# A change to a kernel

A Trainium2 kernel in raw Bass. Each change is traced through the code before it is run; then its result is given, and at the end why.

## The inputs

From the reference program:

~~~python
kernel_name = 'mk_lm_tower_d2_tok_ids256_r4_93718d'
~~~

The reference program's inputs, by name, type and shape:

~~~text
x: int32 [32, 512]
L0_tok_freq_bands: float32 [32]
L0_tok_w1: float32 [64, 128]
L0_tok_b1: float32 [128]
L0_tok_gamma: float32 [128]
L0_tok_beta: float32 [128]
L0_tok_w2: float32 [128, 64]
L0_tok_b2: float32 [64]
L0_attn_w_qkv: float32 [64, 192]
L0_attn_b_qkv: float32 [192]
L0_attn_w_proj: float32 [64, 64]
L0_attn_b_proj: float32 [64]
L0_ffn_router_w: float32 [8, 64]
L0_ffn_w1: float32 [8, 64, 64]
L0_ffn_b1: float32 [8, 64]
L0_ffn_w2: float32 [8, 64, 64]
L0_ffn_b2: float32 [8, 64]
L1_attn_Wqkv: float32 [64, 192]
L1_attn_bqkv: float32 [192]
L1_ffn_Wr: float32 [64, 8]
L1_ffn_br: float32 [8]
L1_ffn_W1: float32 [8, 64, 64]
L1_ffn_b1: float32 [8, 64]
L1_ffn_g1: float32 [8, 64]
L1_ffn_be1: float32 [8, 64]
L1_ffn_m1: float32 [8, 64]
L1_ffn_v1: float32 [8, 64]
L1_ffn_W2: float32 [8, 64, 64]
L1_ffn_b2: float32 [8, 64]
L1_ffn_g2: float32 [8, 64]
L1_ffn_be2: float32 [8, 64]
L1_ffn_m2: float32 [8, 64]
L1_ffn_v2: float32 [8, 64]
L1_ffn_Wo: float32 [8, 64, 64]
L1_ffn_bo: float32 [8, 64]
~~~

## The kernel

This version passes the check below. Parts that the changes do not touch are left out, as marked.

~~~python
from contextlib import ExitStack
import numpy as np
import concourse.bass as bass
from concourse import mybir
F32 = mybir.dt.float32
F32R = mybir.dt.float32r
BF16 = mybir.dt.bfloat16
I32 = mybir.dt.int32
ALU = mybir.AluOpType
ACT = mybir.ActivationFunctionType
AX = mybir.AxisListType.X
NB, T, D = 32, 512, 64
NP = NB // 2
HID = 2 * D
NF = D // 2
# ... lines 16 to 21 stand in the diff
QT = 32
NT = TG // QT
WIN = 64
LN_EPS = 1e-5
BN_EPS = 1e-3
NEG = -1.0e30
ALPHA = 0.99
# ... lines 29 to 35 stand in the diff
for _name, _n in CONST_PARTS:
    CONST_AT[_name] = (_at, _n)
# ... lines 38 to 40 left out
def constants():
# ... lines 42 to 50 left out
    step = np.float32(2.0 * np.pi / T)
    shift = (step * np.arange(T, dtype=np.float32)[None, :]) * np.arange(NF, dtype=np.float32)[:, None]
    shift = shift.astype(np.float64)
    c["shift"] = np.concatenate([np.cos(shift), np.sin(shift)] * 2, 0)
    k, q = np.arange(128)[:, None], np.arange(128)[None, :]
# ... lines 56 to 69 stand in the diff
    c["vmask"] = v
    c["rank"] = np.broadcast_to(np.arange(NE, 0, -1), (128, NE))
# ... lines 72 to 78 left out
    return np.ascontiguousarray(np.concatenate([c[n] for n, _ in CONST_PARTS], 1).astype(np.float32))
class Buffers:
    pass
def allocate(nc, ctx):
    s = Buffers()
    def sb(name, shape, dt=F32):
        return ctx.enter_context(nc.sbuf_tensor(name, shape, dt))
    s.const = sb("const", [128, CONST_COLS])
# ... lines 87 to 101 stand in the diff
    s.moe_w1 = sb("moe_w1", [128, NE, D])
    s.moe_w2 = sb("moe_w2", [128, EP, D])
# ... lines 104 to 107 left out
    s.f1_wr = sb("f1_wr", [128, 128])
# ... lines 109 to 112 left out
    s.f1_wdup = sb("f1_wdup", [128, EP, 2, D])
    s.f1_w = s.z[:, NP:NP + EP, :]
# ... lines 115 to 121 stand in the diff
        n = int(np.prod(shape))
# ... lines 123 to 129 stand in the diff
    s.eps = sb("eps", [128, 1])
    s.one = sb("one", [128, 1])
    s.cols = sb("cols", [128, COL_COUNT])
    return s
COLS = {n: i for i, n in enumerate([
# ... lines 135 to 140 left out
    COLS[_n] = COL_COUNT
    COL_COUNT += _w
def const(s, name, rows=128):
    at, n = CONST_AT[name]
    return s.const[0:rows, at:at + n]
def col(s, name, k=0):
    return s.cols[:, COLS[name] + k:COLS[name] + k + 1]
# ... lines 148 to 151 left out
def later_loads(s, a):
    experts = lambda t, e: t.rearrange("p (e d) -> p e d", e=e)
    loads = []
    for e2 in range(2):
        n = 64 * e2
        hf = slice(n, n + 64)
# ... lines 158 to 161 left out
        for name, key in [("f1_v1", "L1_ffn_v1"), ("f1_b1", "L1_ffn_b1"), ("f1_g1", "L1_ffn_g1"), ("f1_be1", "L1_ffn_be1"), ("f1_m1", "L1_ffn_m1")]:
            loads.append((s.cols[hf, COLS[name]:COLS[name] + NE], a[key].rearrange("e h -> h e")))
# ... lines 164 to 170 stand in the diff
        loads.append((s.moe_w1[hf, :, :], a["L0_ffn_w1"].rearrange("e d h -> d e h")))
        loads.append((s.f1_w1[hf, :, :], a["L1_ffn_W1"].rearrange("e d h -> d e h")))
        loads.append((s.a1_wqk[hf, :], a["L1_attn_Wqkv"][:, e2 * D:e2 * D + D]))
        for m, first in enumerate((2 * D, D)):
# ... lines 175 to 184 left out
        first = (2 * D, D)[e2]
# ... lines 186 to 188 left out
def prepare(nc, s, a):
    with ExitStack() as ctx:
        def sb(name, shape, dt=F32):
            return ctx.enter_context(nc.sbuf_tensor(name, shape, dt))
        def sem(name):
            return ctx.enter_context(nc.semaphore(name))
# ... lines 195 to 207 left out
        ps = [ctx.enter_context(nc.psum_tensor(f"prep_ps{n}", [128, 512], F32)) for n in range(5)]
        zeroed, x_loaded, const_loaded, w1_loaded = sem("zeroed"), sem("x_loaded"), sem("const_loaded"), sem("w1_loaded")
        other_loaded = sem("other_loaded")
        dve, act, pe = sem("prep_dve"), sem("prep_act"), sem("prep_pe")
# ... lines 212 to 214 left out
        w1_loads = [(w1m[0:NF, :], w1[0:NF, :]), (w1m[NF:NF + 1, :], a["L0_tok_b1"].rearrange("(p n) -> p n", p=1))]
        w1_loads += [(s.w1s[32 * n:32 * n + 32, :], w1[NF:D, :]) for n in range(4)]
# ... lines 217 to 223 stand in the diff
                nc.gpsimd.memset(t[:], 0.0).then_inc(zeroed, 1)
            pool.wait_ge(zeroed, len(cleared))
# ... lines 226 to 232 left out
        def _(sc):
            sc.dma_start(s.const[:, 0:FIRST_CONST], a["const"][:, 0:FIRST_CONST]).then_inc(const_loaded, 16)
# ... lines 235 to 257 left out
            nc.tensor.transpose(ps[3][0:NF, 0:NB], mag[:], const(s, "ident", NB)[:, 0:NB]).then_inc(pe, 1)
# ... lines 259 to 263 left out
            def step(ins):
                ins.then_inc(dve, 1)
                n[0] += 1
                ve.wait_ge(dve, n[0])
# ... lines 268 to 311 left out
def derive_weights(nc, s, step):
    p = nc.gpsimd
    def product(out, x, y, op=ALU.mult):
        step(p.tensor_tensor(out, x, y, op))
    def split(high, low, whole):
        step(p.tensor_copy(high, whole))
        product(low, whole, high.bitcast(F32), ALU.subtract)
# ... lines 319 to 324 left out
    for m, own in (("1", slice(0, NE)), ("2", slice(NE, NE + EP))):
# ... lines 326 to 329 left out
    product(s.bn_diag, const(s, "ident").unsqueeze(1).broadcast_to([128, EP, 128]), cols_of(s, "f1_g2").unsqueeze(2).broadcast_to([128, EP, 128]))
    for c in range(2):
# ... lines 332 to 342 stand in the diff
    product(s.raw_moe_b2, s.raw_moe_b2, b2_low)
# ... lines 344 to 349 left out
def done(n):
    return n + (1 + CREDITS)
def give_credits(eng, *semaphores):
    for sem in semaphores:
        eng.sem_inc(sem, CREDITS)
def row(t, n):
    return t[:, bass.ds(n, 1), :].rearrange("p a b -> p (a b)")
class Step:
    def __init__(self, turn, offset, unroll):
        self.turn, self.offset, self.unroll = turn, offset, unroll
        self.n = turn * unroll + offset
        self.k = offset % unroll
    def of(self, size):
        return self.turn * (self.unroll // size) + self.offset // size
def staggered(eng, count, unroll, *stages):
    most = max(lead for lead, _ in stages)
    for n in range(-most, 0):
        for lead, stage in stages:
# ... lines 368 to 376 left out
        for lead, stage in stages:
            if k + lead < last * unroll:
                stage(Step(turns, k + lead, unroll))
def unrolled(count, unroll, *stages):
    most = max(lead for lead, _ in stages)
    for n in range(-most, count):
        for lead, stage in stages:
            if 0 <= n + lead < count:
                stage(Step((n + lead) // unroll, (n + lead) % unroll, unroll))
def pool_copy(nc, s, out, in_):
    ones = s.one[:] if len(in_.shape) == 2 else s.one[:].unsqueeze(2)
    return nc.gpsimd.tensor_tensor(out, in_, ones.broadcast_to(in_.shape), ALU.mult)
def spectral_norm(nc, s, a):
    with ExitStack() as ctx:
        def sb(name, shape, dt=F32):
            return [ctx.enter_context(nc.sbuf_tensor(f"sn_{name}{k}", shape, dt)) for k in range(4)]
        def ps(name):
            return [ctx.enter_context(nc.psum_tensor(f"sn_{name}{k}", [128, T], F32)) for k in range(4)]
        def sem(name):
            return ctx.enter_context(nc.semaphore("sn_" + name))
        loads = later_loads(s, a)
# ... lines 398 to 461 left out
            def low(at):
                n, k = at.n, at.k
                ve.wait_ge(s_wh, done(n))
                ve.wait_ge(s_hid, done(n - 4))
                nc.vector.scalar_tensor_tensor(out=wl[k][:], in0=s.w1s[:], scalar=s.phase[:, bass.ds(n, 1)], in1=wh[k][:].bitcast(F32),
                                               op0=ALU.mult, op1=ALU.subtract).then_inc(s_wl, 1)
# ... lines 468 to 473 left out
def tokenizer_output(nc, s):
    with ExitStack() as ctx:
# ... lines 476 to 478 left out
        s_g, s_y, s_h, s_derived, s_last, s_scaled = [ctx.enter_context(nc.semaphore("to_" + x)) for x in ("g", "y", "h", "derived", "last", "scaled")]
        block = ctx.enter_context(nc.Block())
        @block.scalar
        def _(sc):
            give_credits(sc, s_g)
            def gelu(at):
                sc.wait_ge(s_y, done(at.n - 4))
                nc.scalar.activation(g[at.k][:], s.z[:, bass.ds(at.n * 2, 2), :], ACT.Gelu, scale=col(s, "gamma"),
                                     bias=col(s, "beta")).then_inc(s_g, 1)
# ... lines 488 to 491 left out
            def step(ins):
                ins.then_inc(s_derived, 1)
                n[0] += 1
                pool.wait_ge(s_derived, n[0])
            derive_weights(nc, s, step)
        @block.tensor
        def _(te):
            give_credits(te, s_y)
            def product(at):
                te.wait_ge(s_g, done(at.n))
                te.wait_ge(s_h, done(at.n - 4))
                nc.tensor.matmul(y[at.k][0:64, :], s.tok_w2[:], g[at.k][:, 0, :], start=True, stop=True)
                nc.tensor.matmul(y[at.k][64:128, :], s.tok_w2[:], g[at.k][:, 1, :], start=True, stop=True).then_inc(s_y, 1)
# ... lines 505 to 507 left out
            nc.tensor.matmul(p_scale[:], const(s, "mean128"), s.feat[:], start=True, stop=True).then_inc(s_last, 1)
        @block.vector
        def _(ve):
            give_credits(ve, s_h)
            def bias(at):
                ve.wait_ge(s_y, done(at.n))
                nc.vector.tensor_scalar(row(s.h, at.n), y[at.k][:], col(s, "tok_b2"), None, ALU.add).then_inc(s_h, 1)
            staggered(nc.vector, NP, 4, (0, bias))
            ve.wait_ge(s_last, 1)
            nc.vector.tensor_tensor(col(s, "a0_bp"), p_bias[:, 0:1], col(s, "a0_bp"), ALU.add)
            ve.wait_ge(s_last, 2)
            w2 = s.f1_w2[:].rearrange("p a b -> p (a b)")
            nc.vector.scalar_tensor_tensor(out=w2, in0=p_scale[:], scalar=float(HID), in1=w2, op0=ALU.mult, op1=ALU.mult)
# ... lines 521 to 530 stand in the diff
            return [ctx.enter_context(nc.sbuf_tensor(f"{tag}_{name}{k}", [128, T], F32)) for k in range(4)]
        sq, ln, rstd = sb("sq"), sb("ln"), sb("rstd")
        cen, var = [[ctx.enter_context(nc.psum_tensor(f"{tag}_{x}{k}", [128, T], F32)) for k in range(4)] for x in ("cen", "var")]
        s_cen, s_sq, s_var, s_ln, s_rstd, s_z, s_feat = [ctx.enter_context(nc.semaphore(f"{tag}_s_{x}"))
# ... lines 535 to 537 left out
        def _(te):
            give_credits(te, s_cen, s_var)
            def centre(at):
                te.wait_ge(s_z, done(at.n - 4))
                nc.tensor.matmul(cen[at.k][:], const(s, "center"), row(s.h, at.n), start=True, stop=True).then_inc(s_cen, 1)
# ... lines 543 to 548 left out
        def _(sc):
# ... lines 550 to 559 left out
            def root(at):
                sc.wait_ge(s_ln, done(at.n))
                sc.wait_ge(s_z, done(at.n - 4))
                nc.scalar.activation(rstd[at.k][:], ln[at.k][:], ACT.Exp, scale=-0.5).then_inc(s_rstd, 1)
            staggered(nc.scalar, NP, 4, (0, root), (1, logarithm), (3, squares))
        @block.vector
        def _(ve):
            give_credits(ve, s_z)
            def normalise(at):
                ve.wait_ge(s_rstd, done(at.n))
                nc.vector.tensor_tensor(row(s.z, at.n), cen[at.k][:], rstd[at.k][:], ALU.mult).then_inc(s_z, 1)
            staggered(nc.vector, NP, 4, (0, normalise))
# ... lines 572 to 586 stand in the diff
                    pool.wait_ge(s_z, done(at.n))
# ... lines 588 to 793 stand in the diff
            return [ctx.enter_context(nc.sbuf_tensor(f"me_{name}{k}", shape, dt)) for k in range(n)]
        def ps(name, shape, n=1):
            return [ctx.enter_context(nc.psum_tensor(f"me_{name}{k}", shape, F32)) for k in range(n)]
        PAIRS = 4
# ... lines 798 to 800 left out
        high, first_of, second_of, top, gap, w_best, w_next = [
            sb(x, [128, groups] + ([NE] if x == "high" else []), F32R if x == "high" else F32, n=1)[0]
# ... lines 803 to 806 left out
        p_1, p_c, p_y, p_t, p_r = ps("p1", [128, 2, T])[0], ps("pc", [128, 2, T])[0], ps("py", [128, T], 2), ps("pt", [128, T])[0], ps("pr", [128, T])[0]
# ... lines 808 to 810 left out
        s_zero, s_hz, s_t, s_ct, s_w1, s_c, s_g, s_gw, s_w2, s_h = [
            ctx.enter_context(nc.semaphore("me_" + x)) for x in ("zero", "hz", "t", "ct", "w1", "c", "g", "gw", "w2", "h")]
        block = ctx.enter_context(nc.Block())
        half = [slice(0, 64), slice(64, 128)]
# ... lines 815 to 824 left out
        def _(te):
            give_credits(te, s_t, s_w1, s_c, s_w2, s_rl, s_rt)
            def logits_of(at):
                c = at.of(16)
                if at.k == 0:
                    te.wait_ge(s_route, LINKS * c + (LINKS * (CREDITS - 1) + 1))
                    for j in range(PAIRS):
                        mm = nc.tensor.matmul(p_r[32 * j:32 * j + 32, :], s.moe_wr[:, 0:32], row(s.z, PAIRS * c + j), start=True, stop=True, skip_group_check=True)
# ... lines 833 to 836 left out
                        mm = nc.tensor.transpose(p_r[:, tile * 128:tile * 128 + 128], logits_t[:, tile * 128:tile * 128 + 128], const(s, "ident"))
# ... lines 838 to 893 left out
            def fetch(at):
                if at.k % 8 == 0:
                    sc.wait_ge(s_t, done(at.of(8)))
                    sc.wait_ge(s_c, done(at.n - 9))
                    nc.scalar.activation(ct[at.of(8) % 2][:], p_t[:], ACT.Copy).then_inc(s_ct, 1)
# ... lines 899 to 986 left out
        def sb(name, shape, n=2):
            return [ctx.enter_context(nc.sbuf_tensor(f"da_{name}{k}", shape, F32)) for k in range(n)]
        def ps(name, shape):
            return ctx.enter_context(nc.psum_tensor("da_" + name, shape, F32))
        swapped = sb("zswap", [128, T])
        q, kk, qd = sb("q", [128, T]), sb("k", [128, T]), sb("qd", [128, T - CHUNK])
        v, kd = sb("v", [128, 2, CHUNKS, D]), sb("kd", [128, 2, CHUNKS, D])
        sm = sb("sm", [128, 2, CHUNKS, CHUNK])
        state = sb("state", [128, CHUNKS - 1, 2 * D], n=1)[0]
        p_qk, p_v, p_s, p_w, p_y = ps("pqk", [128, 2, T]), ps("pv", [128, 2, T]), ps("ps", [128, 2, T]), ps("pw", [128, T]), ps("py", [128, T])
# ... lines 997 to 999 left out
        half = [slice(0, 64), slice(64, 128)]
# ... lines 1001 to 1004 left out
            def fetch(at):
                k, z = at.k, row(s.z, at.n)
                sp.wait_ge(s_qk, done(at.n - 2))
                for x in range(2):
                    sp.dma_start(swapped[k][half[x], :], z[half[1 - x], :]).then_inc(s_zin[k], 16)
# ... lines 1010 to 1069 left out
            def fetch(at):
                k = at.k
                sc.wait_ge(s_qk, done(at.n))
                sc.wait_ge(s_s, done(at.n - 2))
                sc.wait_ge(s_qd, done(at.n - 2))
                nc.scalar.activation(q[k][:], p_qk[:, 0, :], ACT.Identity, bias=col(s, "a1_bq"))
                nc.scalar.activation(kk[k][:], p_qk[:, 1, :], ACT.Identity, bias=col(s, "a1_bk")).then_inc(s_qkd, 1)
# ... lines 1077 to 1088 left out
                nc.vector.scalar_tensor_tensor(out=kd[k][:].rearrange("p b c d -> p (b c) d"), in0=fetched[:, 1], scalar=const(s, "chunk_k"), in1=bias[1],
                                               op0=ALU.mult, op1=ALU.add).then_inc(s_vd, 1)
# ... lines 1091 to 1115 left out
        def sb(name, shape):
            return ctx.enter_context(nc.sbuf_tensor("sr_" + name, shape, F32))
# ... lines 1118 to 1120 left out
        ps = [ctx.enter_context(nc.psum_tensor(f"sr_p{k}", [128, 4, 128], F32)) for k in range(6)]
        s_p, s_v, s_a = [ctx.enter_context(nc.semaphore("sr_" + x)) for x in ("pe", "dve", "act")]
# ... lines 1123 to 1130 left out
                    nc.tensor.matmul(ps[1 + ep][:, c, :], wide_w[:, c, 2 * ep:2 * ep + 2, :].rearrange("p a b -> p (a b)"), const(s, "ident"),
                                     start=True, stop=True).then_inc(s_p, 1)
# ... lines 1133 to 1149 left out
            def step(ins):
                ins.then_inc(s_v, 1)
                n[0] += 1
                ve.wait_ge(s_v, n[0])
# ... lines 1154 to 1166 left out
def soft_experts(nc, s, out):
    with ExitStack() as ctx:
        def sb(name, shape, n=2):
            return [ctx.enter_context(nc.sbuf_tensor(f"se_{name}{k}", shape, F32)) for k in range(n)]
        def ps(name, shape, n=1):
            return [ctx.enter_context(nc.psum_tensor(f"se_{name}{k}", shape, F32)) for k in range(n)]
# ... lines 1173 to 1175 left out
        p_1, p_2, p_y, p_t = ps("p1", [128, 2, T], 2), ps("p2", [128, 2, T])[0], ps("py", [128, T])[0], ps("pt", [128, T])[0]
        s_hr, s_w1, s_a1, s_w2, s_a2, s_wo, s_res, s_t, s_rows, *s_zin = [
            ctx.enter_context(nc.semaphore("se_" + x)) for x in ("hr", "w1", "s_a1", "w2", "s_a2", "wo", "s_res", "t", "s_rows", "zin0", "zin1")]
        s_out = [ctx.enter_context(nc.semaphore(f"se_out{k}")) for k in range(2)]
# ... lines 1180 to 1182 left out
        half = [slice(0, 64), slice(64, 128)]
# ... lines 1184 to 1228 left out
                        mm = nc.tensor.transpose(p_t[:, c * 128:c * 128 + 128], res[slot][:, c::4], const(s, "ident"))
# ... lines 1230 to 1242 left out
            def fetch(at):
                slot, ep = where(at)
                if ep == EP - 1:
                    sc.wait_ge(s_t, done(at.of(4)))
                    sc.wait_ge(s_out[slot], at.of(8) * 16 + 16)
                    nc.scalar.activation(rows[slot][:].rearrange("p b t c -> p t b c"), p_t[:].rearrange("p (t b c) -> p t b c", t=4, b=2),
                                         ACT.Copy).then_inc(s_rows, 1)
            unrolled(EP * NP, 8, (3, relu), (0, fetch))
        @block.vector
        def _(ve):
# ... lines 1253 to 1260 left out
            def residual(at):
# ... lines 1262 to 1270 left out
        def _(sp):
            for x in s_out:
                sp.sem_inc(x, 16)
            def fetch(at):
                k, z = at.k, row(s.z, at.n)
                sp.wait_ge(s_w1, done(EP * at.n - (EP + 1)))
                for x in range(2):
                    sp.dma_start(swapped[k][half[x], :], z[half[1 - x], :]).then_inc(s_zin[k], 16)
            def store(at):
                sp.wait_ge(s_rows, done(at.n))
                sp.dma_start(out[bass.ds(at.n * 2, 2), :, :].rearrange("b (p t) c -> p b (t c)", t=4),
                             rows[at.k][:].rearrange("p b t c -> p b (t c)")).then_inc(s_out[at.k], 16)
            unrolled(NP, 2, (2, fetch), (0, store))
            for x in s_out:
                sp.wait_ge(x, 16 * (1 + NP // 2))
def build(nc, a, out):
    with ExitStack() as ctx:
        s = allocate(nc, ctx)
        prepare(nc, s, a)
# ... lines 1290 to 1298 stand in the diff
        decayed_attention(nc, s)
        layer_norm(nc, s, "ln3", features=True)
# ... lines 1301 to 1320 left out
~~~

## The check

Each version is built for the chip and then run in the instruction-level simulator with its race detector on. The run must end, and the outputs must be finite and agree with the reference within bounds. A version can fail by a data race, a semaphore race, a deadlock, NaN or inf, wrong values, a read of memory that it has not written, or a refusal by the build. The simulator fills memory that was never written with NaN and refuses most reads of bytes that still belong to an earlier tile.

## Change 1, to the kernel above

~~~diff
--- before.py
+++ after.py
@@ -16,6 +16,7 @@
 NE = 8
 EP = NE // 2
 NH, DH = 8, 8
+HL = NH // 2
 ROUTES = 32
 KW, DIL = 31, 2
 TG = T // DIL
@@ -29,7 +30,7 @@
 def window_start(t):
     return min(max(t * QT - KW // 2, 0), TG - WIN)
 CONST_PARTS = [("ident", 128), ("dft", 4 * 2 * NF), ("shift", T), ("center", 128), ("mean64", 128), ("mean128", 128),
-               ("decay", 128), ("chunk_q", 128), ("chunk_k", 1), ("winmask", 2 * WIN), ("headmask", NH), ("vmask", 18), ("rank", NE),
+               ("decay", 128), ("chunk_q", 128), ("chunk_k", 1), ("winmask", 3 * WIN), ("headmask", HL), ("vmask", 18), ("rank", NE),
                ("pick", EP * 128), ("moe_b2", 2)]
 CONST_AT = {}
 _at = 0
@@ -56,14 +57,13 @@
     c["decay"] = np.where(q >= k, np.power(float(np.float32(ALPHA)), np.maximum(q - k, 0)), 0.0) / np.sqrt(D)
     c["chunk_q"] = np.broadcast_to(np.power(float(np.float32(ALPHA)), q + 1) / np.sqrt(D), (128, 128))
     c["chunk_k"] = np.power(float(np.float32(ALPHA)), 127 - k)
-    mask = np.full((2, 128, WIN), NEG)
-    for half in range(2):
-        for r in range(128):
-            p = half * 128 + r
-            first = min(max(p - KW // 2, 0), TG - KW) - window_start(p // QT)
-            mask[half, r, first:first + KW] = 0.0
-    c["winmask"] = mask.transpose(1, 0, 2).reshape(128, -1)
-    c["headmask"] = np.kron(np.ones((2, 1)), np.kron(np.eye(NH), np.ones((DH, 1))))
+    mask = np.full((3, QT, WIN), NEG)
+    for kind, tile in enumerate((0, 1, NT - 1)):
+        for r in range(QT):
+            first = min(max(tile * QT + r - KW // 2, 0), TG - KW) - window_start(tile)
+            mask[kind, r, first:first + KW] = 0.0
+    c["winmask"] = np.tile(mask.transpose(1, 0, 2).reshape(QT, -1), (4, 1))
+    c["headmask"] = np.kron(np.ones((4, 1)), np.kron(np.eye(HL), np.ones((DH, 1))))
     v = np.zeros((128, 18))
     v[:WIN, 0:8] = v[WIN:2 * WIN, 8:16] = 1.0
     v[:WIN, 16] = v[WIN:2 * WIN, 17] = 1.0
@@ -87,15 +87,14 @@
     s.h = sb("h", [128, NP, T])
     s.z = sb("z", [128, NB, T])
     s.pick = sb("pick_r", [128, EP, 128], F32R)
-    s.winmask = sb("winmask_b", [128, 2, NH, WIN], BF16)
+    s.winmask = sb("winmask_b", [128, 3, HL, WIN], BF16)
     s.ident_b = sb("ident_b", [128, 128], BF16)
     s.shift = sb("shift_r", [128, T], F32R)
     s.w1s = sb("tok_w1s", [128, HID])
     s.phase = sb("tok_phase", [128, NB])
     s.tok_bias = sb("tok_bias", [128, NB])
     s.tok_w2 = sb("tok_w2", [128, D])
-    s.a0_qkh = sb("a0_qkh", [128, 128], F32R)
-    s.a0_qkl = sb("a0_qkl", [128, 128], F32R)
+    s.a0_wqk = sb("a0_wqk", [128, 2, 128])
     s.a0_wv = sb("a0_wv", [128, 128])
     s.a0_wp = sb("a0_wp", [128, 128])
     s.moe_wr = sb("moe_wr", [128, 128])
@@ -115,7 +114,7 @@
     s.f1_r = s.z[:, NP + EP, :]
     s.feat = sb("feat", [128, T])
     s.bn_diag = s.feat[:].rearrange("p (e n) -> p e n", e=EP)
-    s.raw = sb("raw", [128, 128 + EP * D + 2 * D + 3 * (NE + EP)])
+    s.raw = sb("raw", [128, 128 + EP * D + 3 * (NE + EP)])
     at = 0
     def part(*shape):
         nonlocal at
@@ -123,7 +122,7 @@
         at += n
         return s.raw[:, at - n:at]
     s.raw_moe_b2 = part(128)
-    s.raw_bo, s.raw_a0_qk = part(EP, D), part(2 * D)
+    s.raw_bo = part(EP, D)
     s.bn_var, s.bn_scale, s.bn_shift = part(NE + EP), part(NE + EP), part(NE + EP)
     s.loaded = ctx.enter_context(nc.semaphore("loaded"))
     s.bn_ready = ctx.enter_context(nc.semaphore("bn_ready"))
@@ -164,7 +163,7 @@
         for name, key in [("f1_v2", "L1_ffn_v2"), ("moe_b1", "L0_ffn_b1"), ("f1_b2", "L1_ffn_b2"), ("f1_g2", "L1_ffn_g2"),
                           ("f1_be2", "L1_ffn_be2"), ("f1_m2", "L1_ffn_m2")]:
             loads.append((s.cols[hf, COLS[name]:COLS[name] + EP], a[key].rearrange("(p two) h -> two h p", two=2)[e2]))
-        loads.append((s.raw_a0_qk[hf, :], a["L0_attn_w_qkv"][:, 0:2 * D]))
+        loads.append((s.a0_wqk[hf, :, hf], a["L0_attn_w_qkv"][:, 0:2 * D].rearrange("d (n e) -> d n e", n=2)))
         loads.append((s.a0_wv[hf, hf], a["L0_attn_w_qkv"][:, 2 * D:3 * D]))
         loads.append((s.a0_wp[hf, hf], a["L0_attn_w_proj"]))
         loads.append((s.moe_wr[hf, NE * e2:NE * e2 + NE], a["L0_ffn_router_w"].rearrange("e d -> d e")))
@@ -217,7 +216,7 @@
         w1_loads += [(s.cols[0:NF, COLS["freq"]:COLS["freq"] + 1], column(a["L0_tok_freq_bands"]))]
         others = [(s.const[:, FIRST_CONST:], a["const"][:, FIRST_CONST:]), (col(s, "gamma"), column(a["L0_tok_gamma"])),
                   (col(s, "beta"), column(a["L0_tok_beta"])), (s.tok_w2[:], a["L0_tok_w2"])]
-        cleared = [s.cols, s.a0_wv, s.a0_wp, s.moe_wr, s.f1_wr, s.raw]
+        cleared = [s.cols, s.a0_wqk, s.a0_wv, s.a0_wp, s.moe_wr, s.f1_wr, s.raw]
         @block.gpsimd
         def _(pool):
             for t in cleared:
@@ -332,11 +331,10 @@
         product(s.f1_wdup[:, :, c, :], s.f1_wo[:], cols_of(s, "f1_be2").unsqueeze(2).broadcast_to([128, EP, D]))
         product(s.f1_wdup[:, :, c, :], s.f1_wdup[:, :, c, :], s.raw_bo.rearrange("p (e d) -> p e d", e=EP), ALU.add)
     step(p.tensor_scalar(cols_of(s, "f1_be2"), cols_of(s, "f1_be2"), -1.0, None, ALU.mult))
-    wm = const(s, "winmask").rearrange("p (a w) -> p a w", a=2)
-    for hf in range(2):
-        step(p.tensor_copy(s.winmask[:, hf, :, :], wm[:, hf, :].unsqueeze(1).broadcast_to([128, NH, WIN])))
+    wm = const(s, "winmask").rearrange("p (a w) -> p a w", a=3)
+    for kind in range(3):
+        step(p.tensor_copy(s.winmask[:, kind, :, :], wm[:, kind, :].unsqueeze(1).broadcast_to([128, HL, WIN])))
     step(p.tensor_copy(s.ident_b[:], const(s, "ident")))
-    split(s.a0_qkh[:], s.a0_qkl[:], s.raw_a0_qk)
     b2_high, b2_low = [const(s, "moe_b2")[:, n:n + 1].broadcast_to([128, 128]) for n in range(2)]
     step(p.tensor_copy(s.moe_b2[:], s.raw_moe_b2))
     product(s.raw_moe_b2, s.raw_moe_b2, s.moe_b2[:].bitcast(F32), ALU.subtract)
@@ -521,10 +519,7 @@
             nc.vector.memset(s.feat[:], 0.0).then_inc(s_scaled, 1)
             ve.wait_ge(s_scaled, 1)
 def window_buffers(nc, ctx):
-    q = [ctx.enter_context(nc.sbuf_tensor(f"na_q{k}", [128, 2, 2, TG], F32)) for k in range(2)]
-    v = [ctx.enter_context(nc.sbuf_tensor(f"na_v{k}", [128, 2 * NT, 2, NH // 2, 18], F32))
-         for k in range(2)]
-    return q, v
+    return [ctx.enter_context(nc.sbuf_tensor(f"na_v{k}", [128, 2 * NT, 2, HL, 18], F32)) for k in range(2)]
 def layer_norm(nc, s, tag, features=False, windows=None):
     with ExitStack() as ctx:
         def sb(name):
@@ -572,15 +567,14 @@
         @block.gpsimd
         def _(pool):
             if windows:
-                q, v = windows
-                for t in (*q, *v):
+                for t in windows:
                     nc.gpsimd.memset(t[:], 0.0).then_inc(s_feat, 1)
-                pool.wait_ge(s_feat, 4)
-                for t in v:
+                pool.wait_ge(s_feat, 2)
+                for t in windows:
                     sums = t[:, :, :, :, 16:18].rearrange("p a b c d -> p (a b c) d")
                     nc.gpsimd.tensor_tensor(sums, sums, const(s, "vmask")[:, 16:18].unsqueeze(1).broadcast_to([128, 2 * NT * NH, 2]), ALU.add)\
                         .then_inc(s_feat, 1)
-                pool.wait_ge(s_feat, 6)
+                pool.wait_ge(s_feat, 4)
             if features:
                 give_credits(pool, s_feat)
                 def add(at):
@@ -588,206 +582,215 @@
                     pool.wait_ge(s_feat, done(at.n - 1))
                     nc.gpsimd.tensor_tensor(s.feat[:], s.feat[:], row(s.z, at.n), ALU.add).then_inc(s_feat, 1)
                 staggered(nc.gpsimd, NP, 4, (0, add))
-def stack_high(nc, s, zs, zrow):
-    return pool_copy(nc, s, zs[:], zrow.unsqueeze(1).broadcast_to([128, 2, T]))
-def stack_low(nc, zs, zrow, b):
-    own, other = slice(64 * b, 64 * b + 64), slice(64 - 64 * b, 128 - 64 * b)
-    return nc.vector.tensor_tensor(zs[other, b, :], zrow[own, :], zs[own, b, :].bitcast(F32), ALU.subtract)
-def neighbourhood_attention(nc, s, q, v):
+def neighbourhood_attention(nc, s, v):
     with ExitStack() as ctx:
         def sb(name, shape, dt=F32, n=2):
             return [ctx.enter_context(nc.sbuf_tensor(f"na_{name}{k}", shape, dt)) for k in range(n)]
-        def ps(name, n=1):
-            return [ctx.enter_context(nc.psum_tensor(f"na_{name}{k}", [128, 512], F32)) for k in range(n)]
+        def ps(name, shape, n=1):
+            return [ctx.enter_context(nc.psum_tensor(f"na_{name}{k}", shape, F32)) for k in range(n)]
         def sem(name):
             return ctx.enter_context(nc.semaphore("na_" + name))
-        zt, zs = sb("zt", [128, T]), sb("zs", [128, 2, T], F32R)
-        kk = sb("k", [128, 2, TG])
-        kblk = [s.z[:, NP + NH * k:NP + NH * k + NH, :].rearrange("p h (two t) -> p h two t", two=2) for k in range(2)]
-        diff, e = sb("diff", [128, NH * WIN]), sb("e", [128, NH * WIN])
-        rowmax = sb("rowmax", [128, NH])
-        et = sb("et", [128, NH // 2, 128])
-        rden = sb("rden", [128, NH // 2, 2])
-        on = sb("on", [128, 2, D])
-        ot = sb("ot", [128, 2, TG])
-        p_s, p_t, p_o, p_prep, p_out = ps("ps", 2), ps("pt", 2), ps("po", 2), ps("pprep")[0], ps("pout")[0]
-        p_ot = p_out
-        s_zt, s_high, s_low, s_prep, s_prepd, s_k, s_score, s_max, s_diff, s_e, s_et, s_etd, s_o, s_rden, s_on, s_ot, s_otd, s_out, s_h = [
-            sem(x) for x in ("zt", "high", "low", "prep", "prepd", "k", "score", "max", "diff", "e", "et", "etd", "o", "rden", "on", "ot", "otd", "out", "h")]
+        TURNS = 2 * NP
+        GROUPS = 2 * 2 * HL
+        kblk = [s.z[:, NP + HL * k:NP + HL * k + HL, :].rearrange("p h (two t) -> p h two t", two=2) for k in range(2)]
+        q, kk = sb("q", [128, 2, TG]), sb("k", [128, 2, TG])
+        e, et, rowmax = sb("e", [128, GROUPS, WIN]), sb("et", [128, GROUPS // 2, 128]), sb("rowmax", [128, GROUPS])
+        rden = sb("rden", [128, GROUPS, 2], n=1)[0]
+        on, ot = sb("on", [128, 2, 2, 2, D]), sb("ot", [128, 2, TG])
+        p_s = ps("ps", [128, 2, 2, HL * WIN], 2)
+        p_t, p_o, p_m = ps("pt", [128, GROUPS // 2, 128])[0], ps("po", [128, 512])[0], ps("pm", [128, 512])[0]
+        s_q, s_qd, s_k, s_kd, s_blk, s_v, s_vd, s_score, s_max, s_diff, s_e, s_et, s_etd, s_o, s_rden, s_on, s_ot, s_otd, s_out, s_h = [
+            sem(x) for x in ("q", "qd", "k", "kd", "blk", "v", "vd", "score", "max", "diff", "e", "et", "etd", "o", "rden", "on", "ot", "otd", "out", "h")]
         block = ctx.enter_context(nc.Block())
-        PREP = 4
-        def group(at):
-            g = at.k % 8
-            return g // 4, g // 2 % 2, g % 2
-        def product(i, part):
-            return i * PREP + part
+        def last_done(semaphore_of, n, count):
+            return semaphore_of(min(n, count - 1))
         @block.gpsimd
         def _(pool):
-            give_credits(pool, s_zt, s_high)
-            def copy(at):
-                if at.k % 8 == 0:
-                    i = at.of(8)
-                    pool.wait_ge(s_prep, done(product(i - 2, PREP - 1)))
-                    stack_high(nc, s, zs[at.k // 8], row(s.z, i)).then_inc(s_high, 1)
-                    pool_copy(nc, s, zt[at.k // 8][:], row(s.z, i)).then_inc(s_zt, 1)
-            staggered(nc.gpsimd, 8 * NP, 16, (0, copy))
+            give_credits(pool, s_blk)
+            def keys_by_head(at):
+                if at.k == 0:
+                    j = at.of(2)
+                    pool.wait_ge(s_kd, done(j))
+                    pool.wait_ge(s_score, done(2 * j - 3))
+                    for h in range(HL):
+                        ins = nc.gpsimd.tensor_tensor(kblk[j % 2][:, h, :, :], kk[j % 2][:],
+                                                      const(s, "headmask")[:, h:h + 1].unsqueeze(2).broadcast_to([128, 2, TG]), ALU.mult)
+                    ins.then_inc(s_blk, 1)
+            unrolled(TURNS, 2, (0, keys_by_head))
         @block.tensor
         def _(te):
-            give_credits(te, s_prep, s_score, s_et, s_o, s_ot, s_out)
-            def prepare_pair(at):
-                if at.k % 2:
-                    return
-                part, b = at.k // 2 % PREP, at.k // 8
-                i = at.of(8)
-                if part == 0:
-                    te.wait_ge(s_low, done(i))
-                if part == 2:
-                    te.wait_ge(s_zt, done(i))
-                te.wait_ge(s_prepd, done(product(i, part) - 1))
-                bank = p_prep
-                if part < 2:
-                    nc.tensor.matmul(bank[:], s.a0_qkh[:], zs[b][:, part, :], start=True, stop=False)
-                    mm = nc.tensor.matmul(bank[:], s.a0_qkl[:], zs[b][:, part, :], start=False, stop=True)
+            give_credits(te, s_q, s_k, s_v, s_score, s_et, s_o, s_ot, s_out)
+            def keys(at):
+                if at.k == 0:
+                    j = at.of(2)
+                    te.wait_ge(s_vd, last_done(done, 2 * j - 2, TURNS))
+                    te.wait_ge(s_otd, done(j - 3))
+                    nc.tensor.matmul(p_m[:], s.a0_wqk[:, 1, :], row(s.z, j), start=True, stop=True).then_inc(s_k, 1)
+            def queries(at):
+                if at.k == 1:
+                    j = at.of(2)
+                    te.wait_ge(s_kd, done(j))
+                    te.wait_ge(s_h, done(j - 3))
+                    nc.tensor.matmul(p_m[:], s.a0_wqk[:, 0, :], row(s.z, j), start=True, stop=True).then_inc(s_q, 1)
+            def window_values(at):
+                j, par = at.of(2), at.k
+                if par == 0:
+                    te.wait_ge(s_qd, done(j))
+                    te.wait_ge(s_otd, done(j - 2))
                 else:
-                    for c in range(4):
+                    te.wait_ge(s_qd, done(min(j + 1, NP - 1)))
+                    te.wait_ge(s_vd, done(at.n - 1))
+                    te.wait_ge(s_h, done(j - 2))
+                by_head = s.a0_wv[:].rearrange("p (x c d) -> p c x d", c=2, d=DH)
+                for t in range(NT):
+                    first = par + DIL * window_start(t)
+                    window = row(s.z, j)[:, first:first + DIL * (WIN - 1) + 1:DIL]
+                    for c in range(2):
+                        mm = nc.tensor.matmul(p_m[WIN * c:WIN * c + WIN, 64 * t:64 * t + 64], window, by_head[:, c],
+                                              start=True, stop=True, skip_group_check=True)
+                mm.then_inc(s_v, 1)
+            def turn(at):
+                if at.k == 1:
+                    j = at.of(2)
+                    te.wait_ge(s_on, done(at.n))
+                    te.wait_ge(s_vd, last_done(done, 2 * j + 3, TURNS))
+                    for par in range(2):
                         for half in range(2):
-                            first = part - 2 + DIL * window_start(4 * half + c)
-                            window = zt[b][:, first:first + DIL * (WIN - 1) + 1:DIL]
-                            mm = nc.tensor.matmul(bank[WIN * half:WIN * half + WIN, c * 128:c * 128 + 128], window, s.a0_wv[:],
-                                                  start=True, stop=True, skip_group_check=True)
-                mm.then_inc(s_prep, 1)
+                            mm = nc.tensor.transpose(p_m[:, par * TG + half * 128:par * TG + half * 128 + 128],
+                                                     on[j % 2][:, par, half, :, :].rearrange("p b d -> p (b d)"), const(s, "ident"))
+                    mm.then_inc(s_ot, 1)
+            def project(at):
+                if at.k == 1:
+                    j = at.of(2)
+                    te.wait_ge(s_otd, last_done(done, j, NP))
+                    te.wait_ge(s_kd, last_done(done, j + 3, NP))
+                    te.wait_ge(s_vd, last_done(done, 2 * j + 4, TURNS))
+                    nc.tensor.matmul(p_m[:], s.a0_wp[:], ot[j % 2][:].rearrange("p a b -> p (a b)"), start=True, stop=True).then_inc(s_out, 1)
             def scores(at):
-                par, half, b = group(at)
-                te.wait_ge(s_diff, done(at.n - 2))
-                if at.k % 8 == 0:
-                    te.wait_ge(s_k, done(at.of(8)))
-                bank = p_s[at.k % 2]
-                nc.tensor.matmul(bank[:, 0:NH * WIN], s.ident_b[:], s.winmask[:, half, :, :], start=True, stop=False, skip_group_check=True)
-                for c in range(4):
+                j, par = at.of(2), at.k
+                te.wait_ge(s_diff, done(2 * at.n - 1))
+                if par == 0:
+                    te.wait_ge(s_qd, done(j))
+                    te.wait_ge(s_blk, done(j))
+                tiles = [(half, c, b, f) for half in range(2) for c in range(4) for b in range(2) for f in range(2)]
+                for half, c, b, f in tiles:
+                    r = slice(32 * (2 * b + f), 32 * (2 * b + f) + 32)
+                    t = 4 * half + c
+                    kind = 0 if t == 0 else 2 if t == NT - 1 else 1
+                    nc.tensor.matmul(p_s[b][QT * c:QT * c + QT, f, half, :], s.ident_b[r, r], s.winmask[r, kind, :, :],
+                                     start=True, stop=False, skip_group_check=True)
+                for half, c, b, f in tiles:
+                    r = slice(32 * (2 * b + f), 32 * (2 * b + f) + 32)
                     t = 4 * half + c
                     w = window_start(t)
-                    mm = nc.tensor.matmul(bank[QT * c:QT * c + QT, 0:NH * WIN], q[at.k // 8][:, b, par, t * QT:t * QT + QT],
-                                          kblk[at.k // 8][:, :, par, w:w + WIN], start=False, stop=True, skip_group_check=True)
+                    mm = nc.tensor.matmul(p_s[b][QT * c:QT * c + QT, f, half, :], q[j % 2][r, par, t * QT:t * QT + QT],
+                                          kblk[j % 2][r, :, par, w:w + WIN], start=False, stop=True, skip_group_check=True)
                 mm.then_inc(s_score, 1)
-            def transposes(at):
-                te.wait_ge(s_e, done(at.n))
-                te.wait_ge(s_etd, done(at.n - 2))
-                for c in range(NH // 2):
-                    mm = nc.tensor.transpose(p_t[at.k % 2][0:2 * WIN, c * 128:c * 128 + 128],
-                                             e[at.k % 2][:, c * 2 * WIN:(c + 1) * 2 * WIN], const(s, "ident"))
-                mm.then_inc(s_et, 1)
-            def values(at):
-                par, half, b = group(at)
-                te.wait_ge(s_etd, done(at.n))
-                te.wait_ge(s_on, done(at.n - 2))
-                for c in range(NH // 2):
-                    for t in range(4):
-                        mm = nc.tensor.matmul(p_o[at.k % 2][QT * t:QT * t + QT, c * 18:c * 18 + 18], et[at.k % 2][0:2 * WIN, c, QT * t:QT * t + QT],
-                                              v[at.k // 8][0:2 * WIN, par * NT + 4 * half + t, b, c, :], start=True, stop=True)
-                mm.then_inc(s_o, 1)
-            def turn(at):
-                if at.k % 2 == 1:
-                    te.wait_ge(s_on, done(at.n))
-                    te.wait_ge(s_otd, done(at.of(2) - 1))
-                    if at.k % 8 == 1:
-                        te.wait_ge(s_h, done(at.of(8) - 1))
-                    nc.tensor.transpose(p_ot[:, 0:128], on[at.k // 2 % 2][:].rearrange("p a b -> p (a b)"), const(s, "ident")).then_inc(s_ot, 1)
-            def project(at):
-                if at.k % 8 == 7:
-                    i = at.of(8)
-                    te.wait_ge(s_otd, done(at.of(2)))
-                    nc.tensor.matmul(p_out[:], s.a0_wp[:], ot[at.k // 8][:].rearrange("p a b -> p (a b)"), start=True, stop=True).then_inc(s_out, 1)
-            staggered(nc.tensor, 8 * NP, 16, (6, transposes), (4, values), (1, project), (2, turn), (9, scores), (16, prepare_pair))
+            def transposes(b):
+                def stage(at):
+                    te.wait_ge(s_e, done(2 * at.n + b))
+                    te.wait_ge(s_etd, done(2 * at.n + b - 1))
+                    for c in range(GROUPS // 2):
+                        mm = nc.tensor.transpose(p_t[:, c, :], e[b][:, 2 * c:2 * c + 2, :].rearrange("p h w -> p (h w)"), const(s, "ident"))
+                    mm.then_inc(s_et, 1)
+                return stage
+            def values(b):
+                def stage(at):
+                    j, par = at.of(2), at.k
+                    te.wait_ge(s_etd, done(2 * at.n + b))
+                    te.wait_ge(s_on, done(at.n - 1))
+                    if b == 0 and par == 0:
+                        te.wait_ge(s_vd, done(at.n))
+                    if b == 0 and par == 1:
+                        te.wait_ge(s_vd, done(at.n))
+                    for f in range(2):
+                        for half in range(2):
+                            for c2 in range(2):
+                                hp = 2 * f + c2
+                                at_col = ((half * 2 + b) * HL + hp) * 18
+                                for t in range(4):
+                                    mm = nc.tensor.matmul(p_o[QT * t:QT * t + QT, at_col:at_col + 18],
+                                                          et[b][:, (f * 2 + half) * 2 + c2, QT * t:QT * t + QT],
+                                                          v[j % 2][:, par * NT + 4 * half + t, b, hp, :], start=True, stop=True, skip_group_check=True)
+                    mm.then_inc(s_o, 1)
+                return stage
+            unrolled(TURNS, 2, (3, scores), (3, first_value := lambda at: window_values(at) if at.k == 0 else None), (5, queries),
+                     (2, transposes(1)), (2, values(0)), (5, keys), (3, lambda at: window_values(at) if at.k == 1 else None),
+                     (3, transposes(0)), (2, values(1)), (0, project), (1, turn))
         @block.scalar
         def _(sc):
             sc.preload_act_table_set("natural_log_exp_and_others")
-            give_credits(sc, s_e, s_etd, s_otd, s_prepd)
-            def fetch_prepared(at):
-                if at.k % 2:
-                    return
-                part, i, k = at.k // 2 % PREP, at.of(8), at.k // 8
-                bank = p_prep
-                sc.wait_ge(s_prep, done(product(i, part)))
-                if part < 2:
-                    if part == 0:
-                        sc.wait_ge(s_k, done(i - 2))
-                        sc.wait_ge(s_score, done(i * 8 - 9))
-                    own = slice(64 * part, 64 * part + 64)
-                    by_parity = bank[:].rearrange("p (t two) -> p two t", two=2)
-                    nc.scalar.activation(q[k][own, part, :, :], by_parity[0:64], ACT.Identity, bias=s.cols[0:64, COLS["a0_bq"]:COLS["a0_bq"] + 1])
-                    ins = nc.scalar.activation(kk[k][own, :, :], by_parity[64:128], ACT.Identity,
-                                               bias=s.cols[64:128, COLS["a0_bk"]:COLS["a0_bk"] + 1])
-                else:
-                    if part == 2:
-                        sc.wait_ge(s_o, done(i * 8 - 9))
-                    for half in range(2):
-                        first = (part - 2) * NT + 4 * half
-                        for head in range(2):
-                            values = bank[WIN * half:WIN * half + WIN, :].rearrange("p (a d) -> p a d", d=2 * DH)[:, :, DH * head:DH * head + DH]
-                            out = v[k][WIN * head:WIN * head + WIN, first:first + 4, :, :, DH * head:DH * head + DH]
-                            ins = nc.scalar.activation(out.rearrange("p a b c d -> p (a b c) d"), values, ACT.Copy)
-                ins.then_inc(s_prepd, 1)
-            def exponential(at):
-                sc.wait_ge(s_diff, done(at.n))
-                sc.wait_ge(s_et, done(at.n - 2))
-                nc.scalar.activation(e[at.k % 2][:], diff[at.k % 2][:], ACT.Exp, scale=float(DH) ** -0.5).then_inc(s_e, 1)
-            def fetch(at):
-                sc.wait_ge(s_et, done(at.n))
-                sc.wait_ge(s_o, done(at.n - 2))
-                nc.scalar.activation(et[at.k % 2][0:2 * WIN, :, :].rearrange("p a b -> p (a b)"), p_t[at.k % 2][0:2 * WIN, :], ACT.Copy).then_inc(s_etd, 1)
+            give_credits(sc, s_qd, s_kd, s_vd, s_e, s_etd, s_otd)
+            def fetch_queries(at):
+                if at.k == 1:
+                    j = at.of(2)
+                    sc.wait_ge(s_q, done(j))
+                    sc.wait_ge(s_score, done(2 * j - 3))
+                    nc.scalar.activation(q[j % 2][:], p_m[:].rearrange("p (t two) -> p two t", two=2), ACT.Identity, bias=col(s, "a0_bq")).then_inc(s_qd, 1)
+            def fetch_keys(at):
+                if at.k == 0:
+                    j = at.of(2)
+                    sc.wait_ge(s_k, done(j))
+                    sc.wait_ge(s_blk, done(j - 2))
+                    nc.scalar.activation(kk[j % 2][:], p_m[:].rearrange("p (t two) -> p two t", two=2), ACT.Identity, bias=col(s, "a0_bk")).then_inc(s_kd, 1)
+            def fetch_values(at):
+                j, par = at.of(2), at.k
+                sc.wait_ge(s_v, done(at.n))
+                sc.wait_ge(s_o, done(2 * (at.n - 4) + 1))
+                for c in range(2):
+                    hf = slice(WIN * c, WIN * c + WIN)
+                    out = v[j % 2][hf, par * NT:par * NT + NT, :, :, DH * c:DH * c + DH]
+                    ins = nc.scalar.activation(out.rearrange("p t b h d -> p (t b h) d"), p_m[hf, :].rearrange("p (x d) -> p x d", d=DH), ACT.Copy)
+                ins.then_inc(s_vd, 1)
+            def exponential(b):
+                def stage(at):
+                    sc.wait_ge(s_diff, done(2 * at.n + b))
+                    nc.scalar.activation(e[b][:], e[b][:], ACT.Exp, scale=float(DH) ** -0.5).then_inc(s_e, 1)
+                return stage
+            def fetch(b):
+                def stage(at):
+                    sc.wait_ge(s_et, done(2 * at.n + b))
+                    sc.wait_ge(s_o, done(2 * (at.n - 1) + b))
+                    nc.scalar.activation(et[b][:], p_t[:], ACT.Copy).then_inc(s_etd, 1)
+                return stage
             def fetch_output(at):
-                if at.k % 2 == 1:
-                    par, half, _ = group(at)
-                    sc.wait_ge(s_ot, done(at.of(2)))
-                    if at.k % 8 == 1:
-                        sc.wait_ge(s_out, done(at.of(8) - 2))
-                    nc.scalar.activation(ot[at.k // 8][:, par, half * 128:half * 128 + 128], p_ot[:, 0:128], ACT.Copy).then_inc(s_otd, 1)
-            staggered(nc.scalar, 8 * NP, 16, (7, exponential), (5, fetch), (1, fetch_output), (15, fetch_prepared))
+                if at.k == 1:
+                    j = at.of(2)
+                    sc.wait_ge(s_ot, done(j))
+                    sc.wait_ge(s_out, done(j - 2))
+                    nc.scalar.activation(ot[j % 2][:].rearrange("p a b -> p (a b)"), p_m[:], ACT.Copy).then_inc(s_otd, 1)
+            unrolled(TURNS, 2, (3, lambda at: fetch_values(at) if at.k == 0 else None), (5, fetch_queries), (2, fetch(1)), (3, exponential(0)),
+                     (5, fetch_keys), (3, lambda at: fetch_values(at) if at.k == 1 else None), (3, exponential(1)), (3, fetch(0)), (1, fetch_output))
         @block.vector
         def _(ve):
-            give_credits(ve, s_low, s_max, s_diff, s_k, s_rden, s_on, s_h)
-            def low(at):
-                if at.k % 8 == 0:
-                    i = at.of(8)
-                    ve.wait_ge(s_high, done(i))
-                    stack_low(nc, zs[at.k // 8], row(s.z, i), 0)
-                    stack_low(nc, zs[at.k // 8], row(s.z, i), 1).then_inc(s_low, 1)
-            def keys_by_head(at):
-                part, i, b = at.k % 8, at.of(8), at.k // 8
-                if 3 <= part < 6:
-                    if part == 3:
-                        ve.wait_ge(s_prepd, done(product(i, 1)))
-                        ve.wait_ge(s_score, done(i * 8 - 9))
-                    for h in ((0, 1), (2, 3, 4), (5, 6, 7))[part - 3]:
-                        ins = nc.vector.tensor_scalar(kblk[b][:, h, :, :], kk[b][:], const(s, "headmask")[:, h:h + 1], None, ALU.mult)
-                    if part == 5:
-                        ins.then_inc(s_k, 1)
-            def maximum(at):
-                ve.wait_ge(s_score, done(at.n))
-                sc_ = p_s[at.k % 2][:, 0:NH * WIN].rearrange("p (h w) -> p h w", h=NH)
-                nc.vector.tensor_reduce(rowmax[at.k % 2][:], sc_, AX, ALU.max).then_inc(s_max, 1)
-                ve.wait_ge(s_max, done(at.n))
-                ve.wait_ge(s_e, done(at.n - 2))
-                nc.vector.tensor_tensor(diff[at.k % 2][:].rearrange("p (h w) -> p h w", h=NH), sc_,
-                                        rowmax[at.k % 2][:].unsqueeze(2).broadcast_to([128, NH, WIN]), ALU.subtract).then_inc(s_diff, 1)
+            give_credits(ve, s_max, s_diff, s_rden, s_on, s_h)
+            def maximum(b):
+                def stage(at):
+                    ve.wait_ge(s_score, done(at.n))
+                    scored = p_s[b][:].rearrange("p f a (h w) -> p (f a h) w", w=WIN)
+                    nc.vector.tensor_reduce(rowmax[b][:], scored, AX, ALU.max).then_inc(s_max, 1)
+                    ve.wait_ge(s_max, done(2 * at.n + b))
+                    ve.wait_ge(s_et, done(2 * (at.n - 1) + b))
+                    nc.vector.tensor_tensor(e[b][:], scored, rowmax[b][:].unsqueeze(2).broadcast_to([128, GROUPS, WIN]), ALU.subtract).then_inc(s_diff, 1)
+                return stage
             def normalise(at):
-                _, _, b = group(at)
-                ve.wait_ge(s_o, done(at.n))
-                o = p_o[at.k % 2][:, 0:72].rearrange("p (c d) -> p c d", c=NH // 2)
-                nc.vector.reciprocal(rden[at.k % 2][:], o[:, :, 16:18]).then_inc(s_rden, 1)
+                j, par = at.of(2), at.k
+                ve.wait_ge(s_o, done(2 * at.n + 1))
+                o = p_o[:, 0:GROUPS * 18].rearrange("p (g d) -> p g d", d=18)
+                nc.vector.reciprocal(rden[:], o[:, :, 16:18]).then_inc(s_rden, 1)
                 ve.wait_ge(s_rden, done(at.n))
-                ve.wait_ge(s_ot, done(at.of(2) - 2))
-                nc.vector.tensor_tensor(on[at.k // 2 % 2][:, b, :].rearrange("p (c h d) -> p c h d", c=NH // 2, h=2),
-                                        o[:, :, 0:16].rearrange("p c (h d) -> p c h d", h=2),
-                                        rden[at.k % 2][:].unsqueeze(3).broadcast_to([128, NH // 2, 2, DH]), ALU.mult).then_inc(s_on, 1)
+                ve.wait_ge(s_ot, done(j - 2))
+                nc.vector.tensor_tensor(on[j % 2][:, par].rearrange("p a b (h c d) -> p (a b h) c d", c=2, d=DH),
+                                        o[:, :, 0:16].rearrange("p g (c d) -> p g c d", c=2),
+                                        rden[:].unsqueeze(3).broadcast_to([128, GROUPS, 2, DH]), ALU.mult).then_inc(s_on, 1)
             def residual(at):
-                if at.k % 8 == 7:
-                    i = at.of(8)
-                    ve.wait_ge(s_out, done(i))
-                    h = row(s.h, i).rearrange("p (t two) -> p two t", two=2)
-                    nc.vector.scalar_tensor_tensor(out=h, in0=p_out[:].rearrange("p (two t) -> p two t", two=2), scalar=col(s, "a0_bp"),
+                if at.k == 1:
+                    j = at.of(2)
+                    ve.wait_ge(s_out, done(j))
+                    h = row(s.h, j).rearrange("p (t two) -> p two t", two=2)
+                    nc.vector.scalar_tensor_tensor(out=h, in0=p_m[:].rearrange("p (two t) -> p two t", two=2), scalar=col(s, "a0_bp"),
                                                    in1=h, op0=ALU.add, op1=ALU.add).then_inc(s_h, 1)
-            staggered(nc.vector, 8 * NP, 16, (16, low), (8, maximum), (15, keys_by_head), (3, normalise), (1, residual))
+            unrolled(TURNS, 2, (3, maximum(0)), (3, maximum(1)), (2, normalise), (0, residual))
 def mixture_of_experts(nc, s):
     with ExitStack() as ctx:
         def sb(name, shape, dt=F32, n=2):
@@ -1290,9 +1293,9 @@
         spectral_norm(nc, s, a)
         tokenizer_output(nc, s)
         with ExitStack() as inner:
-            q, v = window_buffers(nc, inner)
-            layer_norm(nc, s, "ln0", windows=(q, v))
-            neighbourhood_attention(nc, s, q, v)
+            v = window_buffers(nc, inner)
+            layer_norm(nc, s, "ln0", windows=v)
+            neighbourhood_attention(nc, s, v)
         layer_norm(nc, s, "ln1")
         mixture_of_experts(nc, s)
         layer_norm(nc, s, "ln2")
~~~

### Trace

1. Hunks in order.
 - Constants: HL = 4, winmask becomes 3 kinds of 32 rows tiled four times, headmask becomes 4 columns.
 - Allocation: `s.winmask` is [128,3,4,64], `s.a0_wqk` replaces `a0_qkh`/`a0_qkl`/`raw_a0_qk`, and the load and the `cleared` list follow.
 - `derive_weights`: three winmask copies, and the q/k split is removed.
 - `window_buffers` returns only v. The layer-norm memset counts drop from 4 and 6 to 2 and 4.
 - `neighbourhood_attention` is rewritten. PSUM becomes p_s (2 tensors), p_t, p_o and one p_m shared by keys, queries, values, turn and project. Loops use `unrolled` instead of `staggered`, and `build` passes v only.

2. PSUM space. p_s[b] is 2·2·256 fp32 = 4 KiB, so two of them take 4 banks. p_t is 8·128 fp32 = 2 banks; p_o and p_m take one each. That is 8 of 8. It fits.

3. Weights and counts. `s.a0_wqk` joins `cleared`, so the blocks off the diagonal are zero before the load writes `[hf, :, hf]`. The layer norm runs two memsets (s_feat to 2), then two adds (to 4), and the waits agree. The kblk views take z rows 16 to 23, 4 rows per slot. headmask `kron(ones(4,1), kron(eye(4), ones(8,1)))` has 4·32 = 128 rows. Sound.

4. Does any engine order form a cycle? Trip n on TensorE issues scores(n+3), even values(n+3), queries(n+5), transposes1(n+2), values0(n+2), keys(n+5), odd values(n+3), transposes0(n+3), values1(n+2), project(n), turn(n+1). scores(n+3) needs diff of turn n+2, which needs `s_et` of transposes1(n+1), issued a trip earlier. project for j at n = 2j+1 needs kd(j+3) and vd(2j+4), whose products are issued earlier in the same trip. turn needs on(n+1), from normalise a trip earlier. ScalarE's fetch1(n+2) needs `s_o` of values1(n+1), also a trip earlier. No cycle appears.

5. Score accumulation. `p_s[b][QT*c:QT*c+QT, f, half, :]` places each (b, f) in its own bank, since the f stride is 512 fp32. Each row tile 2b+f therefore has its own bank, and no two row tiles write one bank. The two halves, 256 columns each, share the bank and the quadrant c.

6. Do those halves disturb each other? The first loop issues every mask product with `start=True`, half 0 for all c, b, f, then half 1. The Trainium skill (PSUM page) says a starting matmul clears the written bits of the whole 2 KiB bank over the quadrants it writes. For c = 0, b = 0, f = 0, the half 1 mask clears the bits of columns 0..255 that half 0 has just set. The second loop's half 0 product has `start=False`, finds the bits clear and overwrites. The mask is lost for half 0, so tiles 0 to 3 attend to all 64 window keys rather than 31. Values there are finite and wrong. `skip_group_check=True` silences the complaint.

7. Reuse of p_m, first trips. Each new write needs the previous reader finished.
 - n = -5: keys j=0.
 - n = -4: queries j=0 waits kd(0).
 - n = -3: values(0) waits qd(0); keys j=1 waits `s_vd` done(min(0,31)), so vd(0).
 - n = -2: queries j=1 waits kd(1); values(1) waits qd(1) and vd(0).
 - n = -1: values(2), with j = 1 and par = 0, is the next p_m writer.

8. What orders values(2) after ScalarE's read of values(1)? Its own waits are `te.wait_ge(s_qd, done(j))`, qd(1), and `te.wait_ge(s_otd, done(j - 2))`, otd(-1), met by credits. ScalarE at n = -2 runs fetch_queries(j=1), fetch1(0), exp0(1), then fetch_values(1), so qd(1) precedes that read and says nothing about its end.

9. Could an indirect wait carry it? After values(1), TensorE issues transposes0(1), waiting `s_e` done(2) (exp0(1), before the fetch) and `s_etd` done(1) (fetch1(0), before it). values1(0) waits etd(1). scores(2) waits `s_diff` done(3), which comes from VectorE after `s_et` done(1), a TensorE signal; blk(1) follows kd(1), signalled at n = -3. None comes after vd(1).

10. Middle trip. For j = 2, values(4) at n = 1 follows turn(1) at n = 0, which waits `s_vd` done(min(2j+3, 31)), vd(3). The wait that guards the even values in steady state lives in `turn`; at n = -2 that stage would be turn(-1), which `unrolled` skips. So the hole is only at j = 1, and there TensorE may write p_m while ScalarE reads it.

11. Last trips. project(29), j = 14, writes p_m, which VectorE's residual(29) reads, then signals h(14). At n = 30, turn(31) writes p_m. It waits on(31) and vd(31). VectorE at n = 29 issues normalise(31) before residual(29), so on(31) does not cover that read. In steady state queries waits `s_h` done(j-3), but at n = 30 there are no queries or values left. For j = 14, values(31) waits h(13), so that earlier turn is covered. A second unordered pair stands at the tail.

12. Weighing. Two unordered TensorE-write against reader pairs on p_m exist, at j = 1 and at the last turn. The mask loss of step 6 is certain too, but can show only when outputs are compared. The detector meets the values(2) against fetch_values(1) pair while the run is still in its prologue. The forecast is a data race on the p_m bank, with wrong values behind it.

Verdict before the run: it fails with a data race (chance of passing: 3 in 100).

### Result

The version failed with a data race.

~~~text
PsumBankConflict: PSUM bank conflict (core 0): PE WRITE(na_pm0) and the earlier Activation READ(na_pm0) both use PSUM bank 7, partitions 0-31, and nothing orders them: the earlier instruction is Activation instruction #181 and engine PE is only synchronized with Activation instructions through #180.
Prior Instruction I-7252 : ACT Activation wait:S[na_o]>=12 out=[dt.float32@na_v0_set+1152:[[2304, 64], [18, 64], [1, 8]]] in=[dt.float32@na_pm0_set:[[512, 64], [1, 512]], 0, 1, 0] func=ActivationFunctionType.Copy 
Current Instruction I-1754 :  PE Matmult wait:S[na_otd]>=16 out=[dt.float32@na_pm0_set:[[512, 64], [1, 64]]] in=[dt.float32@a0_wv_set:[[128, 128], [16, 8], [1, 8]], dt.float32@z_set+512:[[16384, 128], [2, 64]]] start_tensor_calc=True stop_tensor_calc=True tile_size=(128, 64) tile_position=(0, 0) 
~~~

## Trying a fix

Step 8 found it: the matmul waiting on `na_otd` >= 16 is values(2), and Activation #181 is the second half of fetch_values(1), whose `s_vd` nobody awaits. Step 11's missing `s_h` wait in `turn` and step 6's cleared mask bits are mended too.

~~~diff
--- before.py
+++ after.py
@@ -637,4 +637,5 @@
                 if par == 0:
                     te.wait_ge(s_qd, done(j))
+                    te.wait_ge(s_vd, done(at.n - 1))
                     te.wait_ge(s_otd, done(j - 2))
                 else:
@@ -655,4 +656,5 @@
                     te.wait_ge(s_on, done(at.n))
                     te.wait_ge(s_vd, last_done(done, 2 * j + 3, TURNS))
+                    te.wait_ge(s_h, done(j - 1))
                     for par in range(2):
                         for half in range(2):
@@ -679,5 +681,5 @@
                     kind = 0 if t == 0 else 2 if t == NT - 1 else 1
                     nc.tensor.matmul(p_s[b][QT * c:QT * c + QT, f, half, :], s.ident_b[r, r], s.winmask[r, kind, :, :],
-                                     start=True, stop=False, skip_group_check=True)
+                                     start=half == 0, stop=False, skip_group_check=True)
                 for half, c, b, f in tiles:
                     r = slice(32 * (2 * b + f), 32 * (2 * b + f) + 32)
~~~

Even values now follow vd(n-1), signalled one trip earlier, and turn(j) follows h(j-1), also a trip earlier, so neither wait closes a cycle. Only half 0's mask starts a bank and quadrant; half 1's mask finds clear bits and overwrites, and both products then add. No space changes. The remaining risk is a wrong value or ordering that the early stop hid, such as `a0_bq` not filling both partition halves in left-out loads. Chance of passing: 85 in 100.

The patched version passed the check.

The run shows that the patched version has no race left that the detector reports, and that its outputs agree; it was not run on a chip. The patch cures the fault and keeps the change; away from the first and last trips the two new waits were already implied. No run tested the `turn` wait alone. Two wordings in the try are false. "second half of fetch_values(1)": the output offset 1152 lies in partition 0, so it is the c = 0 copy, the first. "nobody awaits": the stage `values(0)` for turn 1, which trace step 4 calls values0, awaits vd(1), but only after the window product values(2) is issued.

## Why change 1 failed

The deciding rule is the message's, and the Trainium skill's PSUM page agrees: a TensorE write and a ScalarE read of one bank and quadrant at once raise PSUM_COLLISION and can return wrong data. On a chip the two accesses could meet, with that error and wrong data (not run). In the old kernel `s_prepd` `done(product(i, part) - 1)` guarded every write of `p_prep`, and one 512-column mask product started each score bank.

The trace in hindsight. The forecast was right. Steps 8 and 9 decided it. Step 11's second pair is real, since residual(29) follows normalise(31), but no run shows that fault. The run stopped at the race, before outputs were compared, so it did not itself test step 12's "wrong values behind it". The patched version starts only half 0's masks, which keeps the bits that step 6 saw cleared.

To carry over. When one PSUM bank is shared by several products in a software pipeline, check that each write is ordered after the end of the last read, by its own wait or through earlier waits, and check the first and last trips, where stages carrying such a wait are skipped. Where two accumulation groups are open in one bank and quadrant, a later start clears the earlier group's written bits. If the groups use disjoint columns, letting only the first matmul there start is one cure.
